# A change to a kernel

A Trainium2 kernel in raw Bass. Each change is traced through the code before it is run; then its result is given, and at the end why.

## The inputs

From the reference program:

~~~python
kernel_name = 'mk_seq_postln_d2_jaxref_r8_50f977'
~~~

The reference program's inputs, by name, type and shape:

~~~text
L0_attn_x: float32 [8, 512, 128]
L0_attn_Wq: float32 [128, 128]
L0_attn_Wm: float32 [128, 128]
L0_attn_W1: float32 [128, 256]
L0_attn_W2: float32 [256, 128]
L0_attn_g1: float32 [128]
L0_attn_b1: float32 [128]
L0_attn_g2: float32 [128]
L0_attn_b2: float32 [128]
L0_ffn_router_w: float32 [64, 128]
L0_ffn_w_gate: float32 [64, 128, 96]
L0_ffn_w_up: float32 [64, 128, 96]
L0_ffn_w_down: float32 [64, 96, 128]
L0_ffn_ws_gate_up: float32 [128, 192]
L0_ffn_ws_down: float32 [96, 128]
L1_attn_ln_w: float32 [128]
L1_attn_ln_b: float32 [128]
L1_attn_Wh: float32 [128, 512]
L1_attn_bh: float32 [512]
L1_attn_Wqk: float32 [128, 128]
L1_attn_bqk: float32 [128]
L1_attn_qk_w: float32 [4, 128]
L1_attn_qk_b: float32 [4, 128]
L1_attn_rel_table: float32 [32]
L1_attn_Wout: float32 [256, 128]
L1_attn_bout: float32 [128]
L1_ffn_Wg: float32 [8, 128]
L1_ffn_W1: float32 [8, 512, 128]
L1_ffn_b1: float32 [8, 512]
L1_ffn_Wo: float32 [128, 256]
L1_ffn_bo: float32 [128]
~~~

## The kernel

This version passes the check below. Parts that the changes do not touch are left out, as marked.

~~~python
import numpy as np
import concourse.bass as bass
from concourse import mybir
from contextlib import ExitStack
F32 = mybir.dt.float32
F32R = mybir.dt.float32r
I32 = mybir.dt.int32
U32 = mybir.dt.uint32
ALU = mybir.AluOpType
ACT = mybir.ActivationFunctionType
AX = mybir.AxisListType
P = 128
B, L, D = 8, 512, 128
T = B * L
NT = L // P
PAIRS = B // 2
EPS = 1e-5
H0, DH = 8, 16
ATTN_EPS = 1e-6
E0, K0N, F0, CAP = 64, 8, 96, 64
EP = E0 // 2
EP_EARLY = 12
ROW = D + E0
# ... lines 24 to 26 left out
G, HID, QK = 32, 256, 128
# ... lines 28 to 37 left out
def bcast_last(ap, n):
    shape = list(ap.shape) + [n]
    return ap.unsqueeze(len(shape) - 1).broadcast_to(shape)
def bcast_mid(ap, n):
    return ap.unsqueeze(1).broadcast_to([ap.shape[0], n, ap.shape[1]])
def bucket_runs():
# ... lines 44 to 53 left out
            runs[-1] = (runs[-1][0], runs[-1][1] + 1, b)
        else:
            runs.append((n, 1, b))
# ... lines 57 to 62 stand in the diff
        keep = {}
        def k(name, shape, dt=F32):
            keep[name] = sb("c_" + name, shape, dt)
# ... lines 66 to 79 left out
        self.setup_loaded = sem("c_setup_loaded")
        self.setup_skew = sem("c_setup_skew")
        self.setup_pool = sem("c_setup_pool")
        self.act_setup = sem("c_setup_act")
        self.setup_cols = sem("c_setup_cols")
        self.n_loads = 19
# ... lines 86 to 113 left out
    def setup_sync(self, sp):
# ... lines 115 to 125 left out
        assert len(loads) == self.n_loads
        for dst, src in loads:
            sp.dma_start(dst, src).then_inc(self.setup_loaded, 16)
    def setup_sync_skew(self, sp):
        k, G2 = self.k, 2 * G - 1
        sp.wait_ge(self.setup_pool, self.pool_ext)
# ... lines 132 to 137 stand in the diff
    def setup_pool_early(self, pool):
        g, k = self.nc.gpsimd, self.k
        c = [0]
        def chain(ins):
            c[0] += 1
            ins.then_inc(self.setup_pool, 1)
            pool.wait_ge(self.setup_pool, c[0])
        pool.wait_ge(self.setup_loaded, 16 * self.n_loads)
        chain(g.memset(k["ext"][:, :], 0.0))
        for n0, cnt, b in bucket_runs():
            for n in range(n0, n0 + cnt):
                ins = g.tensor_scalar(k["ext"][:, G - 1 + n:G + n], k["rel"][:, b:b + 1], BIAS_SCALE, None, ALU.mult)
        chain(ins)
        self.pool_ext = c[0]
        chain(g.memset(k["biasT"][:, :], MASKED))
        self.pool_masked = c[0]
        chain(g.memset(k["ltmask"][:, :], 0.0))
        for q in range(P // G - 1):
            chain(g.memset(k["ltmask"][q * G:(q + 1) * G, (q + 1) * G:P], 1.0))
        g.memset(k["one11"][:, :], 1.0)
        g.memset(k["mhalf"][:, :], -0.5)
        g.memset(k["eps"][:, :], EPS)
        chain(g.memset(k["ones_f"][:, :], 1.0))
        g.tensor_copy(k["ones"][:, :], k["ones_f"][:, :])
        g.iota(k["iota8"][:, :], pattern=[[1, E1]], base=0, channel_multiplier=0, allow_small_or_imprecise_dtypes=True)
        chain(g.memset(k["sel_f"][:, :, :], 0.0))
        for o in (0, E1):
            chain(g.affine_select(out=k["sel_f"][:, :, :], in_=k["sel_f"][:, :, :], compare_op=ALU.not_equal, fill=1.0, base=-o,
                                  pattern=[[-1, E1], [0, P]], channel_multiplier=1))
        chain(g.tensor_copy(k["sel"][:, :, :], k["sel_f"][:, :, :]))
        g.tensor_copy(k["bout_hi"][:, :], k["bout"][:, :, :].rearrange("o j d -> o (j d)"))
        chain(g.tensor_copy(k["bo_hi"][:, :], k["bo16"][:, :]))
        g.tensor_tensor(k["bout_lo"][:, :], k["bout"][:, :, :].rearrange("o j d -> o (j d)"), k["bout_hi"][:, :].bitcast(F32), ALU.subtract)
        chain(g.tensor_tensor(k["bo_lo"][:, :], k["bo16"][:, :], k["bo_hi"][:, :].bitcast(F32), ALU.subtract))
        self.pool_consts = c[0]
        self.pool_chain = chain
        self.pool_c = c
# ... lines 175 to 194 left out
    def setup_pe(self, pe):
        t, k, bank = self.nc.tensor, self.k, self.bank
        pe.wait_ge(self.setup_loaded, 16 * self.n_loads)
        pe.wait_ge(self.setup_pool, self.pool_consts)
# ... lines 199 to 209 left out
    def setup_act(self, act):
        a, k, bank = self.nc.scalar, self.k, self.bank
        act.wait_ge(self.setup_cols, 1)
        a.copy(k["cols"][:, :], bank[3][:, 0:NROWS])
        a.copy(k["woT"][:, :, :], bank[3][:, 128:128 + 2 * D].rearrange("p (h d) -> p h d", h=2)).then_inc(self.act_setup, 1)
        act.wait_ge(self.setup_cols, 2)
        a.copy(k["vb"][:, :], bank[7][0:1, 0:HID])
        a.copy(k["bcols"][:, :], bank[3][:, 0:3]).then_inc(self.act_setup, 1)
    @staticmethod
    def bodies(eng, body):
        body(eng, 0, 1, r=0)
        body(eng, 1, 0, r=1, a=0)
        body(eng, 0, 1, r=2, a=1, f=0)
# ... lines 223 to 226 left out
        body(eng, 1, 0, r=B - 1, a=B - 2, f=B - 3, t=B - 4)
        body(eng, 0, 1, a=B - 1, f=B - 2, t=B - 3)
        body(eng, 1, 0, f=B - 1, t=B - 2)
        body(eng, 0, 1, t=B - 1)
    def sync(self, sp):
# ... lines 232 to 234 left out
        for q in range(4):
            if q >= 2:
                sp.wait_ge(s["w1_mm"], 2 * (q - 1))
            dst = b[f"g{q % 2}"][:, :, :].rearrange("p h l -> p (h l)").rearrange("p (n d) -> p n d", d=D)
            sp.dma_start(dst, self.inputs["W1e"][2 * q:2 * q + 2].rearrange("e (c p) d -> p (e c) d", p=P)).then_inc(self.w1_loaded[q % 2], 16)
        def body(sp, ur, ua, r=None, a=None, f=None, t=None):
# ... lines 241 to 252 left out
    def store_out(self, sp, f, u):
        dst = self.out_view[f] if isinstance(f, int) else self.out_view[bass.ds(f, 1)].rearrange("o p j d -> (o p) j d")
        sp.dma_start(dst, self.b[f"outb{u}"][:, :].rearrange("p (j d) -> p j d", d=D)).then_inc(self.out_stored[u], 16)
    def pool(self, pool):
        g, b, s, k = self.nc.gpsimd, self.b, self.s, self.k
        def rstd(name, n, step, at, done):
            var = b["mv_" + name][:, :].rearrange("p (j t) -> p j t", t=2)[:, :, 1]
# ... lines 260 to 269 left out
        def body(pool, ur, ua, r=None, a=None, f=None, t=None):
# ... lines 271 to 293 left out
            if r is not None:
# ... lines 295 to 297 left out
                mv = b["mv_r"][:, :].rearrange("p (j t) -> p j t", t=2)
                var = mv[:, :, 1]
# ... lines 300 to 320 left out
    def act(self, act):
        a_, b, s, k, bank = self.nc.scalar, self.b, self.s, self.k, self.bank
        cols, SIG = k["cols"], ACT.Sigmoid
        X, Y, Z = bank[5], bank[6], bank[7]
# ... lines 325 to 391 left out
    def dve(self, dve):
        v, b, s, k, bank = self.nc.vector, self.b, self.s, self.k, self.bank
        cols = k["cols"]
        X, Y, Z = bank[5], bank[6], bank[7]
# ... lines 396 to 401 left out
        def stats(name, src, n):
            st = b["st_" + name][:, :].rearrange("p (j t) -> p j t", t=6)
            mv = b["mv_" + name][:, :].rearrange("p (j t) -> p j t", t=2)
# ... lines 405 to 412 left out
        def norm(name, dst, src, rs, done):
            mv = b["mv_" + name][:, :].rearrange("p (j t) -> p j t", t=2)
# ... lines 415 to 418 left out
        def prod(a, step, src, dst, bias=None):
# ... lines 420 to 425 left out
        def half(f, kk):
            e, h = divmod(kk, 2)
            dve.wait_ge(s["sig"], 16 * f + (kk + 1))
            dve.wait_ge(s["a_mm"], 16 * f + (kk + 1))
            if h == 0 and e >= 3:
                dve.wait_ge(s["acc"], 7 * f + (e - 2))
            if h == 0 and e < 2 and not first(f):
                dve.wait_ge(s["acc"], 7 * f + (e - 1))
            col = 21 + 4 * e + h
            v.scalar_tensor_tensor(out=b[f"g{e % 2}"][:, h, :], in0=bank[2 * (kk % 2) + 1][:, :], scalar=cols[:, col:col + 1],
                                   in1=b[f"sg{kk % 2}"][:, :], op0=ALU.add, op1=ALU.mult).then_inc(s["g"], 1)
        def weigh(f, uf, e):
            dve.wait_ge(s["g"], 16 * f + (2 * e + 2))
            dve.wait_ge(s["cb_mm"], 8 * f + (e + 1))
            dst = b[f"acc{uf}"] if e == 0 else b[f"g{e % 2}"]
# ... lines 441 to 462 left out
                ins = v.tensor_tensor(b["mask"][:, :], b["zap"][:, :], b["lgs"][:, :], ALU.not_equal)
# ... lines 464 to 558 left out
    def pe(self, pe):
        t, b, s, k, bank = self.nc.tensor, self.b, self.s, self.k, self.bank
        X, Y, Z = bank[5], bank[6], bank[7]
        ident = self.ident
        def split3(dst, w_hi, w_lo, x_hi, x_lo, start=True, stop=True):
# ... lines 564 to 593 left out
        def body(pe, ur, ua, r=None, a=None, f=None, t=None):
# ... lines 595 to 598 left out
            for q in range(2 * E1):
# ... lines 600 to 618 left out
                if t_ is not None and q == AT["out"]:
                    pe.wait_ge(s["acc"], 7 * t_ + 7)
                    cb, acc = b[f"combT{ua}"], b[f"acc{ua}"]
                    for j in range(NT):
                        tok = slice(j * P, (j + 1) * P)
                        dst = Y[:, j * D:(j + 1) * D]
# ... lines 625 to 629 left out
                if a is not None:
                    if q == AT["v"]:
                        pe.wait_ge(s["prod5"], 5 * a + 2)
                        for j in (2, 3, 0, 1):
                            if j == 0 and t_ is not None:
                                pe.wait_ge(s["y4"], t_ + 1)
                            dst = (Y, Z)[j // 2][:, (j % 2) * HID:(j % 2 + 1) * HID]
# ... lines 637 to 645 left out
                    if q == AT["sim"]:
# ... lines 647 to 654 left out
                        t.matmul(Z[:, 384:512], b["lk"][:, 2 * P:3 * P], b["lq"][:, 3 * P:L], start=True, stop=True).then_inc(s["off_mm"], 1)
                    if q == AT["off"]:
                        pe.wait_ge(s["t1"], a + 1)
                        t.matmul(X[:, 0:256], b["lk"][:, P:2 * P], b["lq"][:, 2 * P:L], start=True, stop=True).then_inc(s["off_mm"], 1)
# ... lines 659 to 684 left out
                    if q == AT["lg"]:
# ... lines 686 to 690 left out
                        ins.then_inc(s["lg_mm"], 1)
        self.bodies(pe, body)
def build(nc, x_in, Wq, Wm, W1, W2, g1, b1, g2, b2, router_w, w_gate, w_up, w_down, ws_gate_up, ws_down,
          ln_w, ln_b, Wh, bh, Wqk, bqk, qk_w, qk_b, rel_table, Wout, bout, Wg, W1e, b1e, Wo, bo, out):
    ctx = ExitStack()
    with ctx:
        def scope():
            return ExitStack()
        def sb(name, shape, dt=F32, where=ctx):
            return where.enter_context(nc.sbuf_tensor(name, shape, dt))
        def sem(name):
            return ctx.enter_context(nc.semaphore(name))
        table = nc.dram_tensor("token_rows", (T + 1, ROW), F32, kind="Internal").ap()
        contrib = nc.dram_tensor("routed_rows", (NKEY, D), F32, kind="Internal").ap()
        ident = sb("ident", [P, P])
# ... lines 706 to 711 left out
        C = StageC(nc, sb, sem, None)
        AB = scope()
        x1T_all = sb("x1T_all", [P, T], where=AB)
# ... lines 715 to 718 left out
        keyT = sb("keyT", [P, T // 2], where=AB)
# ... lines 720 to 732 left out
        A = scope()
# ... lines 734 to 737 left out
        rw_sb = sb("rw_sb", [E0, D], where=A)
        rwT = sb("rwT", [P, E0], where=A)
        g1_bc = sb("g1_bc", [P, D], where=A)
        g2_bc = sb("g2_bc", [P, D], where=A)
        b12_bc = sb("b12_bc", [P, 2, D], where=A)
        headmask = sb("headmask", [P, D + H0], where=A)
        reset = sb("reset", [P, NT * E0], where=A)
# ... lines 745 to 751 stand in the diff
            for name, cols in dict(x=NT * D, xT=L, feat=NT * D, e=NT * D, featT=L, hT=2 * L, r=NT * D,
                                   lg=NT * E0, zap=NT * E0, mask=NT * E0, ex=NT * E0, incl=NT * E0,
                                   stats=12 * NT, mv=4 * NT, rstd=2 * NT, stats3=6 * NT, mv3=2 * NT, rstd3=NT,
                                   z=NT * H0, kvm=D + H0, top=NT * 8, esum=NT, q=NT * (D + 4), xw=NT * ROW).items():
                s[name] = sb(f"{name}_{u}", [P, cols], where=A)
            s["x1T"] = s["hT"][:, 0:L]
            s["msg"], s["msgT"], s["m2T"], s["a1"], s["a2"] = s["e"], s["xT"], s["featT"], s["feat"], s["e"]
# ... lines 759 to 761 left out
        wgu_l = sb("wgu_late", [P, 2 * (EP - EP_EARLY), 2, F0], where=late)
        wd_l = sb("wd_late", [F0, 2 * (EP - EP_EARLY), D], where=late)
        late.close()
        AB.close()
        C.buffers(sb)
        bank = [ctx.enter_context(nc.psum_tensor(f"bank{k}", [P, 512], F32)) for k in range(8)]
# ... lines 768 to 774 stand in the diff
        x_loaded = [sem(f"x_loaded{u}") for u in range(2)]
        xw_stored = [sem(f"xw_stored{u}") for u in range(2)]
        gathered = [sem(f"gathered{m}") for m in range(8)]
        x_view = x_in.rearrange("b (j p) d -> b p j d", p=P)
        table_view = table[0:T, :].rearrange("(b j p) r -> b p j r", j=NT, p=P)
        zero_view = contrib.rearrange("(n p f) d -> n p (f d)", p=P, f=ZCOLS // D)
        NZ = NKEY * D // (P * ZCOLS)
        def tiles(ap, w=D):
            return ap.rearrange("p (j d) -> p j d", d=w)
        base_rows = base_all[:, :, :].rearrange("p b (j d) -> p b j d", d=D)
# ... lines 785 to 826 left out
        C.bank, C.ident, C.landing, C.base_all = bank, ident, landing, base_all
        C.rows_scattered, C.y_sb = s_["rows_scattered"], s_["y_sb"]
        C.skew = nc.dram_tensor("bias_rows", (G, 2 * G - 1), F32, kind="Internal").ap()
        C.contrib_view = contrib.rearrange("(b j p k) d -> b p j (k d)", j=NT, p=P, k=K0N)
        C.out_view = out.rearrange("b (j p) d -> b p j d", p=P)
        C.inputs = dict(Wq=Wq, ln_w=ln_w, ln_b=ln_b, Wh=Wh, bh=bh, Wqk=Wqk, bqk=bqk, qk_w=qk_w, qk_b=qk_b, rel_table=rel_table,
                        Wout=Wout, bout=bout, Wg=Wg, W1e=W1e, b1e=b1e, Wo=Wo, bo=bo)
        block = ctx.enter_context(nc.Block())
        @block.gpsimd
        def _(pool):
            g = nc.gpsimd
            count = [0]
            def chain(ins):
                count[0] += 1
                ins.then_inc(s_["pool_setup"], 1)
                pool.wait_ge(s_["pool_setup"], count[0])
# ... lines 843 to 852 left out
            g.affine_select(out=hi, in_=hi, compare_op=ALU.is_ge, fill=0.0, base=DH - 1, pattern=[[DH, H0]], channel_multiplier=-1).then_inc(s_["consts_ready"], 1)
            chain(g.memset(reset[:, :], 1.0))
            chain(g.memset(tiles(reset[:, :], E0)[:, :, 0:1], 0.0))
            for u in range(2):
                g.memset(tiles(S[u]["q"][:, :], D + 4)[:, :, D:D + 4], 1.0).then_inc(s_["consts_ready"], 1)
                g.iota(keyc[u][:, :], pattern=[[-K0N * P, NT], [0, E0]], base=NKEY + 1 - K0N * L * PAIRS * u, channel_multiplier=-K0N,
                       allow_small_or_imprecise_dtypes=True).then_inc(s_["consts_ready"], 1)
            g.memset(epsc[:, :], EPS)
            g.memset(mhalf[:, :], -0.5).then_inc(s_["consts_ready"], 1)
            pool.wait_ge(s_["weights_ready"], 16 * 11)
# ... lines 863 to 900 stand in the diff
                g.tensor_tensor(shs[u], sgs[u], sus[u], ALU.mult).then_inc(s_["sh_sb"], 1)
            def base_sum(b, n, u):
                pool.wait_ge(s_["ysh_sb"], n)
                dst = base_all[:, b, :] if isinstance(b, int) else base_all[:, bass.ds(b, 1), :].rearrange("p o d -> p (o d)")
                g.tensor_tensor(dst, dst, yss[u], ALU.add).then_inc(s_["base_sb"], 1)
            for u in range(2):
                pool.wait_ge(xw_stored[u], 32 * PAIRS + 16)
# ... lines 908 to 917 left out
            pool.wait_ge(s_["x1T_kept"], B)
            pool.wait_ge(s_["base_sb"], B)
            pool.wait_ge(s_["zeros_written"], 16 * (NZ + 1))
            for m in range(EP):
                if m >= 8:
                    pool.wait_ge(gathered[m % 8], 16 * (m // 8))
                g.indirect_dma_start(rows_all[:, m * ROW:(m + 1) * ROW], None, table,
                                     bass.IndirectOffsetOnAxis(ap=tok_row[:, m:m + 1], axis=0)).then_inc(gathered[m % 8], 16)
# ... lines 926 to 932 left out
        def _(sp):
            for u in range(2):
                sp.dma_start(tiles(S[u]["x"][:, :]), x_view[PAIRS * u]).then_inc(x_loaded[u], 16)
# ... lines 936 to 940 left out
            for dst, src in smalls:
                sp.dma_start(dst, src).then_inc(s_["weights_ready"], 16)
            C.setup_sync(sp)
            sp.wait_ge(s_["zero_tile"], 1)
# ... lines 945 to 975 stand in the diff
            act.dma_start(wd_e[:, :, :], w_down[0:n].rearrange("e p f -> p e f")).then_inc(s_["early_weights"], 16)
            act.wait_ge(s_["zero_tile"], 1)
# ... lines 978 to 1029 stand in the diff
                n = KL // 2
                act.dma_start(wgu_l[:, k:k + n, 0, :], w_gate[e0:e0 + n].rearrange("e p f -> p e f")).then_inc(s_["late_weights"], 16)
                act.dma_start(wgu_l[:, k:k + n, 1, :], w_up[e0:e0 + n].rearrange("e p f -> p e f")).then_inc(s_["late_weights"], 16)
                act.dma_start(wd_l[:, k:k + n, :], w_down[e0:e0 + n].rearrange("e p f -> p e f")).then_inc(s_["late_weights"], 16)
            C.setup_act(act)
            act.wait_ge(s_["zeros_written"], 16 * (NZ + 1))
            def shared_up(n, u):
                act.wait_ge(s_["sg_mm"], n)
                a.activation(sgs[u], bank[4 * u][0:F0, :], ACT.Silu)
                a.copy(sus[u], bank[4 * u + 1][0:F0, :]).then_inc(s_["su_sb"], 1)
            def shared_down(n, u):
                act.wait_ge(s_["ysh_mm"], n)
                a.copy(yss[u], bank[4 * u + 2][:, :]).then_inc(s_["ysh_sb"], 1)
# ... lines 1043 to 1051 left out
            for m in range(EP):
                act.wait_ge(s_["xgT_mm"], m + 1)
                a.copy(xgT[m % 2][:, :], bank[m % 2][:, 0:P]).then_inc(s_["xgT_sb"], 1)
# ... lines 1055 to 1057 left out
            C.act(act)
        @block.vector
        def _(dve):
            v = nc.vector
            v.memset(landing(), 0.0).then_inc(s_["keyT_mm"], 1)
            v.memset(landing(), 0.0).then_inc(s_["keyT_sb"], 1)
# ... lines 1064 to 1090 stand in the diff
                    mv = tiles(s["mv"][:, :], 2)
                    for k in range(2):
# ... lines 1093 to 1095 left out
                    dve.wait_ge(s_["st1"], n)
                    v.memset(landing(), 0.0)
# ... lines 1098 to 1105 stand in the diff
                        for j in range(NT):
# ... lines 1107 to 1113 stand in the diff
                    dve.wait_ge(s_["xr2"], n)
                    for k, src in enumerate(("a1", "a2")):
                        for j in range(NT):
                            c = slice(j * D, (j + 1) * D)
                            ins = v.scalar_tensor_tensor(out=s["r"][:, c], in0=s[src][:, c], scalar=s["rstd"][:, NT * k + j:NT * k + j + 1],
# ... lines 1119 to 1124 stand in the diff
                        ins = v.bn_stats(st[:, j, :], s["r"][:, j * D:(j + 1) * D])
                    ins.then_inc(s_["st3"], 1)
                    dve.wait_ge(s_["st3"], n)
                    v.memset(landing(), 0.0)
# ... lines 1129 to 1135 stand in the diff
                    dve.wait_ge(xw_stored[u], 32 * i + 16)
# ... lines 1137 to 1144 stand in the diff
                    for j in range(NT):
                        ins = v.max(top[:, j, :], lg[:, j, :])
                    ins.then_inc(s_["pick_step"], 1)
                    dve.wait_ge(s_["pick_step"], 3 * n - 2)
                    v.tensor_tensor(tiles(s["ex"][:, :], E0), lg, bcast_last(top[:, :, 0], E0), ALU.subtract).then_inc(s_["d_sb"], 1)
                    for j in range(NT):
                        ins = v.match_replace(tiles(s["zap"][:, :], E0)[:, j, :], top[:, j, :], lg[:, j, :], NEG)
                    ins.then_inc(s_["pick_step"], 1)
                    dve.wait_ge(s_["pick_step"], 3 * n - 1)
# ... lines 1154 to 1161 stand in the diff
                    dve.wait_ge(s_["soft_step"], 3 * n - 2)
                    v.tensor_reduce(s["esum"][:, :], tiles(s["ex"][:, :], E0), AX.X, ALU.add).then_inc(s_["soft_step"], 1)
                    dve.wait_ge(s_["soft_step"], 3 * n - 1)
# ... lines 1165 to 1170 stand in the diff
                ins.then_inc(s_["round_done"], 1)
                dve.wait_ge(s_["round_done"], rounds[0])
            dve.wait_ge(s_["keyT_sb"], PAIRS + 1)
            for r in range(CAP // 8):
                step(v.max(cand[:, 8 * r:8 * r + 8], keyT[:, :]))
                if r < CAP // 8 - 1:
                    step(v.match_replace(keyT[:, :], cand[:, 8 * r:8 * r + 8], keyT[:, :], 0.0))
# ... lines 1178 to 1183 left out
            v.tensor_scalar(slot_key[:, :], slot_key[:, :], -1.0, float(NKEY), ALU.mult, ALU.add).then_inc(s_["slots_sb"], 1)
# ... lines 1185 to 1190 left out
            for m in range(EP):
# ... lines 1192 to 1194 left out
                v.tensor_tensor(hexp[m % 2][:, :], sil[m % 2][:, :], bank[2 + m % 2][0:F0, P:2 * P], ALU.mult).then_inc(s_["hexp_sb"], 1)
# ... lines 1196 to 1200 left out
        def _(pe):
            t = nc.tensor
            def transposes(dst, src, w=D):
                for j in range(NT):
                    ins = t.transpose(dst[:, j * P:(j + 1) * P], src[:, j * w:j * w + P], ident[:, :])
                return ins
            pe.wait_ge(s_["consts_ready"], 8)
# ... lines 1208 to 1233 stand in the diff
                        ft = s["featT"][:, j * P:(j + 1) * P]
# ... lines 1235 to 1278 stand in the diff
                xs = x1T_all[:, b * L:(b + 1) * L] if isinstance(b, int) else x1T_all[:, bass.ds(b * L, L)]
                t.matmul(bank[4 * u][0:F0, :], wsgu_sb[:, 0:F0], xs, start=True, stop=True)
# ... lines 1281 to 1286 left out
            pe.wait_ge(s_["x1T_kept"], B)
# ... lines 1288 to 1297 left out
            pe.wait_ge(s_["ysh_sb"], B)
            t.transpose(bank[6][0:CAP, 0:E0], slot_key[:, :], ident[0:E0, 0:E0]).then_inc(s_["slotT_mm"], 1)
            pe.wait_ge(s_["early_weights"], 16 * 3)
            for m in range(EP + 2):
                if m == EP_EARLY:
                    pe.wait_ge(s_["late_weights"], 16 * 12)
                if m < EP:
                    pe.wait_ge(gathered[m % 8], 16 * (m // 8 + 1))
                    t.transpose(bank[m % 2][:, 0:P], rows_all[:, m * ROW:m * ROW + D], ident[:, :]).then_inc(s_["xgT_mm"], 1)
# ... lines 1307 to 1329 left out
~~~

## The check

Each version is built for the chip and then run in the instruction-level simulator with its race detector on. The run must end, and the outputs must be finite and agree with the reference within bounds. A version can fail by a data race, a semaphore race, a deadlock, NaN or inf, wrong values, a read of memory that it has not written, or a refusal by the build. The simulator fills memory that was never written with NaN and refuses most reads of bytes that still belong to an earlier tile. The race detector takes semaphore waits and drains, with what follows from them, as order. Queue order serves between TensorE's matmuls and transposes, except in the row-tile case below; on another engine it does not order a compute instruction's write after an earlier compute instruction's read, whatever the distance. It also counts as data races, when nothing orders them, two engines on one PSUM bank and 32-partition quadrant, reads included; two matmuls from different row tiles of one tiling mode into one bank and quadrant; and two Pool instructions in which different Q7 cores both read or both write the same 16 partitions, the cores being counted from each operand's start partition. A wait on an engine's compute instruction covers its earlier compute instructions. Most reads of SBUF or PSUM bytes last written under another tensor's name are refused, padding included.

## Change 1, to the kernel above

~~~diff
--- before.py
+++ after.py
@@ -57,6 +57,14 @@
     return runs
 def first(f):
     return isinstance(f, int) and f == 0
+def stage_a(eng, half):
+    half(eng, p1=(0, 0))
+    half(eng, p1=(0, 1), p2=(0, 0))
+    with eng.Fori(0, PAIRS - 1) as i:
+        half(eng, p1=(i + 1, 0), p2=(i, 1))
+        half(eng, p1=(i + 1, 1), p2=(i + 1, 0), keys=i)
+    half(eng, p2=(PAIRS - 1, 1))
+    half(eng, keys=PAIRS - 1)
 class StageC:
     def __init__(self, nc, sb, sem, region):
         self.nc = nc
@@ -132,6 +140,7 @@
         for j in range(G):
             sp.dma_start(self.skew[j:j + 1, :], k["ext"][0:1, 0:G2]).then_inc(self.setup_skew, 16)
         sp.wait_ge(self.setup_skew, 16 * G)
+        sp.wait_ge(self.setup_pool, self.pool_masked)
         src = bass.AP(tensor=self.skew.tensor, offset=G - 1, ap=[[G2 - 1, G], [1, G]])
         for q in range(P // G):
             sp.dma_start(k["biasT"][q * G:(q + 1) * G, q * G:(q + 1) * G], src).then_inc(self.setup_skew, 16)
@@ -745,7 +754,7 @@
         mhalf = sb("mhalf", [P, 2 * NT], where=A)
         epsc = sb("epsc", [P, 2 * NT], where=A)
         keyc = [sb(f"keyc{u}", [P, NT * E0], where=A) for u in range(2)]
-        keys = sb("keys", [P, NT, 2, E0], where=A)
+        keys_sb = sb("keys", [P, NT, 2, E0], where=A)
         S = []
         for u in range(2):
             s = {}
@@ -768,7 +777,7 @@
         names = """consts_ready weights_ready zero_tile zeros_written xT_mm xT_sb q_mm negq eq feat_sb featT_mm kv_mm featT_sb kvm_sb
         num_mm z_step msg_sb msgT_mm msgT_sb m2T_mm m2T_sb hT_mm hT1_sb mlp_mm st1 mv1 var_eps rstd1
         xr1 xr2 centred r_step st3 mv3 rstd3 x1_sb x1T_mm x1T_sb x1T_kept lg_mm lg_sb pick_step soft_step
-        d_sb ex_sb w_sb incl_sb ka_sb key_sb keyT_mm keyT_sb rwT_mm rwT_sb pool_setup late_weights early_weights
+        d_sb ex_sb w_sb incl_sb ka_sb key_sb keyc_sb keyT_mm keyT_sb rwT_mm rwT_sb pool_setup late_weights early_weights
         round_done slots_sb slotT_mm slot_index sg_mm su_sb sh_sb ysh_mm ysh_sb base_sb
         xgT_mm xgT_sb gu_mm sil_sb hexp_sb y_mm y_sb rows_scattered""".split()
         s_ = {n: sem(n) for n in names}
@@ -863,38 +872,42 @@
             g.tensor_tensor(b12_bc[:, 0, :], b12_bc[:, 0, :], b12_bc[:, 1, :], ALU.add).then_inc(s_["consts_ready"], 1)
             pool.wait_ge(s_["consts_ready"], 8)
             C.setup_pool_early(pool)
-            with pool.Fori(0, PAIRS) as i:
-                for u in range(2):
+            def half(pool, p1=None, p2=None, keys=None):
+                if p2:
+                    i, u = p2
+                    s, n = S[u], 2 * i + (u + 1)
+                    pool.wait_ge(s_["mv1"], n)
+                    var = tiles(s["mv"][:, :], 2)[:, :, 1]
+                    g.tensor_tensor(s["rstd"][:, :], var, epsc[:, :], ALU.add).then_inc(s_["var_eps"], 1)
+                    pool.wait_ge(s_["var_eps"], 2 * n - 1)
+                    g.tensor_tensor(s["rstd"][:, :], s["rstd"][:, :], mhalf[:, :], ALU.pow).then_inc(s_["rstd1"], 1)
+                    pool.wait_ge(s_["mv3"], n)
+                    var = tiles(s["mv3"][:, :], 2)[:, :, 1]
+                    g.tensor_tensor(s["rstd3"][:, :], var, epsc[:, 0:NT], ALU.add).then_inc(s_["var_eps"], 1)
+                    pool.wait_ge(s_["var_eps"], 2 * n)
+                    g.tensor_tensor(s["rstd3"][:, :], s["rstd3"][:, :], mhalf[:, 0:NT], ALU.pow).then_inc(s_["rstd3"], 1)
+                if p1:
+                    i, u = p1
                     s, n = S[u], 2 * i + (u + 1)
                     pool.wait_ge(x_loaded[u], 16 * i + 16)
                     g.tensor_tensor(s["r"][:, :], s["x"][:, :], s["x"][:, :], ALU.add).then_inc(s_["xr1"], 1)
                     pool.wait_ge(s_["xr1"], n)
                     g.tensor_tensor(tiles(s["r"][:, :]), tiles(s["r"][:, :]), bcast_mid(b12_bc[:, 0, :], NT), ALU.add).then_inc(s_["xr2"], 1)
-                for u in range(2):
-                    s, n = S[u], 2 * i + (u + 1)
-                    pool.wait_ge(s_["mv1"], n)
-                    var = tiles(s["mv"][:, :], 2)[:, :, 1]
-                    g.tensor_tensor(s["rstd"][:, :], var, epsc[:, :], ALU.add).then_inc(s_["var_eps"], 1)
-                    pool.wait_ge(s_["var_eps"], 4 * i + (u + 1))
-                    g.tensor_tensor(s["rstd"][:, :], s["rstd"][:, :], mhalf[:, :], ALU.pow).then_inc(s_["rstd1"], 1)
-                for u in range(2):
-                    s, n = S[u], 2 * i + (u + 1)
-                    pool.wait_ge(s_["mv3"], n)
-                    var = tiles(s["mv3"][:, :], 2)[:, :, 1]
-                    g.tensor_tensor(s["rstd3"][:, :], var, epsc[:, 0:NT], ALU.add).then_inc(s_["var_eps"], 1)
-                    pool.wait_ge(s_["var_eps"], 4 * i + (u + 3))
-                    g.tensor_tensor(s["rstd3"][:, :], s["rstd3"][:, :], mhalf[:, 0:NT], ALU.pow).then_inc(s_["rstd3"], 1)
-                for u in range(2):
+                if p2:
+                    i, u = p2
                     s, n = S[u], 2 * i + (u + 1)
                     pool.wait_ge(s_["x1T_sb"], n)
-                    g.tensor_copy(x1T_all[:, bass.ds(i * L + u * (T // 2), L)], S[u]["x1T"]).then_inc(s_["x1T_kept"], 1)
+                    seq = i + PAIRS * u
+                    kept = x1T_all[:, seq * L:(seq + 1) * L] if isinstance(i, int) else x1T_all[:, bass.ds(i * L + u * (T // 2), L)]
+                    g.tensor_copy(kept, s["x1T"]).then_inc(s_["x1T_kept"], 1)
                     pool.wait_ge(s_["incl_sb"], n)
                     g.tensor_tensor(s["incl"][:, :], keyc[u][:, :], s["incl"][:, :], ALU.subtract).then_inc(s_["ka_sb"], 1)
-                    g.tensor_scalar(keyc[u][:, :], keyc[u][:, :], float(-K0N * L), None, ALU.add)
                     pool.wait_ge(s_["ka_sb"], n)
                     pool.wait_ge(s_["keyT_mm"], i + 1)
-                    g.tensor_tensor(keys[:, :, u, :], tiles(s["incl"][:, :], E0), tiles(s["mask"][:, :], E0), ALU.mult).then_inc(s_["key_sb"], 1)
-                    pool.wait_ge(s_["key_sb"], n)
+                    g.tensor_tensor(keys_sb[:, :, u, :], tiles(s["incl"][:, :], E0), tiles(s["mask"][:, :], E0), ALU.mult).then_inc(s_["key_sb"], 1)
+                    g.tensor_scalar(keyc[u][:, :], keyc[u][:, :], float(-K0N * L), None, ALU.add).then_inc(s_["keyc_sb"], 1)
+                    pool.wait_ge(s_["keyc_sb"], n)
+            stage_a(pool, half)
             C.setup_pool_late(pool)
             def shared_product(n, u):
                 pool.wait_ge(s_["su_sb"], n)
@@ -945,31 +958,32 @@
             sp.dma_start(table[T:T + 1, :], zeros[0:1, 0:ROW]).then_inc(s_["zeros_written"], 16)
             for k in range(2 * (PAIRS - 1), NZ):
                 sp.dma_start(zero_view[k], zeros).then_inc(s_["zeros_written"], 16)
+            def load_next(i, u):
+                sp.wait_ge(s_["xT_mm"], 2 * i + u + 1)
+                sp.wait_ge(s_["xr1"], 2 * i + u + 1)
+                sp.dma_start(tiles(S[u]["x"][:, :]), x_view[bass.ds(i + (PAIRS * u + 1), 1)].rearrange("o p j d -> (o p) j d")).then_inc(x_loaded[u], 16)
+            def store(i, u, at):
+                xw = tiles(S[u]["xw"][:, :], ROW)
+                sp.wait_ge(s_["x1_sb"], 2 * i + u + 1)
+                sp.wait_ge(s_["w_sb"], 2 * i + u + 1)
+                sp.dma_start(table_view[at].rearrange("o p j d -> (o p) j d"), xw).then_inc(xw_stored[u], 16)
+                sp.dma_start(base_rows[:, at].rearrange("p o j d -> p (o j) d"), xw[:, :, 0:D]).then_inc(xw_stored[u], 16)
             with sp.Fori(0, PAIRS - 1) as i:
-                for u in range(2):
-                    sp.wait_ge(s_["xT_mm"], 2 * i + u + 1)
-                    sp.wait_ge(s_["xr1"], 2 * i + u + 1)
-                    sp.dma_start(tiles(S[u]["x"][:, :]), x_view[bass.ds(i + (PAIRS * u + 1), 1)].rearrange("o p j d -> (o p) j d")).then_inc(x_loaded[u], 16)
+                load_next(i, 0)
                 for k in range(2):
                     sp.dma_start(zero_view[bass.ds(2 * i + k, 1)].rearrange("o p f -> (o p) f"), zeros).then_inc(s_["zeros_written"], 16)
-                for u in range(2):
-                    sp.wait_ge(s_["x1_sb"], 2 * i + u + 1)
-                    sp.wait_ge(s_["w_sb"], 2 * i + u + 1)
-                    xw = tiles(S[u]["xw"][:, :], ROW)
-                    sp.dma_start(table_view[bass.ds(i + PAIRS * u, 1)].rearrange("o p j d -> (o p) j d"), xw).then_inc(xw_stored[u], 16)
-                    sp.dma_start(base_rows[:, bass.ds(i + PAIRS * u, 1)].rearrange("p o j d -> p (o j) d"), xw[:, :, 0:D]).then_inc(xw_stored[u], 16)
-            for u in range(2):
-                sp.wait_ge(s_["x1_sb"], 2 * (PAIRS - 1) + u + 1)
-                sp.wait_ge(s_["w_sb"], 2 * (PAIRS - 1) + u + 1)
-                xw = tiles(S[u]["xw"][:, :], ROW)
-                sp.dma_start(table_view[PAIRS - 1 + PAIRS * u], xw).then_inc(xw_stored[u], 16)
-                sp.dma_start(base_rows[:, PAIRS - 1 + PAIRS * u], xw[:, :, 0:D]).then_inc(xw_stored[u], 16)
+                load_next(i, 1)
+                store(i, 0, bass.ds(i, 1))
+                store(i, 1, bass.ds(i + PAIRS, 1))
+            store(PAIRS - 1, 0, slice(PAIRS - 1, PAIRS))
+            store(PAIRS - 1, 1, slice(2 * PAIRS - 1, 2 * PAIRS))
             C.setup_sync_skew(sp)
             C.sync(sp)
         @block.scalar
         def _(act):
             a = nc.scalar
             act.wait_ge(s_["weights_ready"], 16 * 11)
+            act.wait_ge(C.setup_loaded, 16 * C.n_loads)
             n = 2 * EP_EARLY
             act.dma_start(wgu_e[:, :, 0, :], w_gate[0:n].rearrange("e p f -> p e f")).then_inc(s_["early_weights"], 16)
             act.dma_start(wgu_e[:, :, 1, :], w_up[0:n].rearrange("e p f -> p e f")).then_inc(s_["early_weights"], 16)
@@ -978,52 +992,49 @@
             act.wait_ge(s_["rwT_mm"], 1)
             a.copy(rwT[:, :], bank[2][:, 0:E0]).then_inc(s_["rwT_sb"], 1)
             act.wait_ge(s_["consts_ready"], 8)
-            with act.Fori(0, PAIRS) as i:
-                for u in range(2):
-                    n = 2 * i + (u + 1)
+            def half(act, p1=None, p2=None, keys=None):
+                if p1:
+                    i, u = p1
+                    s, n = S[u], 2 * i + (u + 1)
                     act.wait_ge(s_["xT_mm"], n)
-                    a.copy(S[u]["xT"][:, :], bank[4 * u][:, :]).then_inc(s_["xT_sb"], 1)
-                for u in range(2):
-                    s, n = S[u], 2 * i + (u + 1)
+                    a.copy(s["xT"][:, :], bank[4 * u][:, :]).then_inc(s_["xT_sb"], 1)
                     act.wait_ge(s_["q_mm"], n)
                     a.activation(s["e"][:, :], bank[4 * u + 1][:, :], ACT.Relu, scale=-1.0).then_inc(s_["negq"], 1)
                     a.copy(tiles(s["q"][:, :], D + 4)[:, :, 0:D], tiles(bank[4 * u + 1][:, :]))
                     act.wait_ge(s_["negq"], n)
                     a.activation(s["e"][:, :], s["e"][:, :], ACT.Exp, scale=-1.0).then_inc(s_["eq"], 1)
-                for u in range(2):
-                    s, n = S[u], 2 * i + (u + 1)
+                if keys is not None:
+                    act.wait_ge(s_["keyT_mm"], keys + 2)
+                    dst = keyT[:, keys * L:(keys + 1) * L] if isinstance(keys, int) else keyT[:, bass.ds(keys * L, L)]
+                    a.copy(dst, bank[3][:, :]).then_inc(s_["keyT_sb"], 1)
+                if p1:
                     act.wait_ge(s_["featT_mm"], n)
                     a.copy(s["featT"][:, :], bank[4 * u][:, :]).then_inc(s_["featT_sb"], 1)
-                for u in range(2):
-                    s, n = S[u], 2 * i + (u + 1)
                     act.wait_ge(s_["msgT_mm"], n)
                     a.copy(s["msgT"][:, :], bank[4 * u][:, :]).then_inc(s_["msgT_sb"], 1)
-                for u in range(2):
-                    s, n = S[u], 2 * i + (u + 1)
+                if p2:
+                    v, m = p2[1], 2 * p2[0] + (p2[1] + 1)
+                    act.wait_ge(s_["x1T_mm"], m)
+                    a.copy(S[v]["x1T"], bank[4 * v][:, :]).then_inc(s_["x1T_sb"], 1)
+                if p1:
                     act.wait_ge(s_["m2T_mm"], n)
                     a.copy(s["m2T"][:, :], bank[4 * u + 2][:, :]).then_inc(s_["m2T_sb"], 1)
-                for u in range(2):
-                    s, n = S[u], 2 * i + (u + 1)
+                if p2:
+                    act.wait_ge(s_["lg_mm"], m)
+                    a.copy(S[v]["lg"][:, :], bank[4 * v + 1][:, 0:NT * E0]).then_inc(s_["lg_sb"], 1)
+                if p1:
                     act.wait_ge(s_["hT_mm"], n)
+                    if not first(i):
+                        act.wait_ge(s_["x1T_kept"], n - 2)
                     a.activation(s["hT"][:, 0:L], bank[4 * u][:, :], ACT.Relu)
                     a.activation(s["hT"][:, L:2 * L], bank[4 * u + 3][:, :], ACT.Relu).then_inc(s_["hT1_sb"], 1)
-                for u in range(2):
-                    n = 2 * i + (u + 1)
-                    act.wait_ge(s_["x1T_mm"], n)
-                    a.copy(S[u]["x1T"], bank[4 * u][:, :]).then_inc(s_["x1T_sb"], 1)
-                for u in range(2):
-                    s, n = S[u], 2 * i + (u + 1)
-                    act.wait_ge(s_["lg_mm"], n)
-                    a.copy(s["lg"][:, :], bank[4 * u + 1][:, 0:NT * E0]).then_inc(s_["lg_sb"], 1)
-                for u in range(2):
-                    s, n = S[u], 2 * i + (u + 1)
-                    act.wait_ge(s_["d_sb"], n)
-                    a.activation(s["ex"][:, :], s["ex"][:, :], ACT.Exp).then_inc(s_["ex_sb"], 1)
-                act.wait_ge(s_["keyT_mm"], i + 2)
-                a.copy(keyT[:, bass.ds(i * L, L)], bank[3][:, :]).then_inc(s_["keyT_sb"], 1)
+                if p2:
+                    act.wait_ge(s_["d_sb"], m)
+                    a.activation(S[v]["ex"][:, :], S[v]["ex"][:, :], ACT.Exp).then_inc(s_["ex_sb"], 1)
+            stage_a(act, half)
             for u in range(2):
                 act.wait_ge(xw_stored[u], 32 * PAIRS + 16)
-            act.wait_ge(s_["key_sb"], B)
+            act.wait_ge(s_["keyc_sb"], B)
             KL = EP - EP_EARLY
             for k in range(0, 2 * KL, KL // 2):
                 e0 = 2 * EP_EARLY + k
@@ -1064,27 +1075,9 @@
             for u in range(2):
                 v.memset(landing(), 0.0).then_inc(xw_stored[u], 16)
             dve.wait_ge(s_["consts_ready"], 8)
-            with dve.Fori(0, PAIRS) as i:
-                for u in range(2):
-                    s, n = S[u], 2 * i + (u + 1)
-                    dve.wait_ge(s_["eq"], n)
-                    v.scalar_tensor_tensor(out=s["feat"][:, :], in0=bank[4 * u + 1][:, :], scalar=0.0, in1=s["e"][:, :],
-                                           op0=ALU.max, op1=ALU.add).then_inc(s_["feat_sb"], 1)
-                for u in range(2):
-                    s, n = S[u], 2 * i + (u + 1)
-                    dve.wait_ge(s_["kv_mm"], n)
-                    v.tensor_tensor(s["kvm"][:, 0:D], bank[4 * u + 2][:, 0:D], headmask[:, 0:D], ALU.mult)
-                    v.tensor_scalar(s["kvm"][:, D:D + H0], headmask[:, D:D + H0], bank[4 * u + 2][:, D:D + 1], None, ALU.mult).then_inc(s_["kvm_sb"], 1)
-                for u in range(2):
-                    s, n = S[u], 2 * i + (u + 1)
-                    dve.wait_ge(s_["num_mm"], n)
-                    v.tensor_scalar(s["z"][:, :], bank[4 * u + 2][:, 256:256 + NT * H0], ATTN_EPS, None, ALU.add).then_inc(s_["z_step"], 1)
-                    dve.wait_ge(s_["z_step"], 2 * n - 1)
-                    v.reciprocal(s["z"][:, :], s["z"][:, :]).then_inc(s_["z_step"], 1)
-                    dve.wait_ge(s_["z_step"], 2 * n)
-                    v.tensor_tensor(s["msg"][:, :].rearrange("p (a c) -> p a c", c=DH), bank[4 * u + 1][:, :].rearrange("p (a c) -> p a c", c=DH),
-                                    bcast_last(s["z"][:, :], DH), ALU.mult).then_inc(s_["msg_sb"], 1)
-                for u in range(2):
+            def half(dve, p1=None, p2=None, keys=None):
+                if p2:
+                    i, u = p2
                     s, n = S[u], 2 * i + (u + 1)
                     dve.wait_ge(s_["mlp_mm"], n)
                     st = tiles(s["stats"][:, :], 6)
@@ -1098,8 +1091,6 @@
                     for k in range(2 * NT):
                         ins = v.bn_aggr(mv[:, k, :], st[:, k, :])
                     ins.then_inc(s_["mv1"], 1)
-                for u in range(2):
-                    s, n = S[u], 2 * i + (u + 1)
                     mv = tiles(s["mv"][:, :], 2)
                     dve.wait_ge(s_["mv1"], n)
                     for k, dst, gain in ((0, "a1", g1_bc), (1, "a2", g2_bc)):
@@ -1107,7 +1098,14 @@
                             ins = v.scalar_tensor_tensor(out=s[dst][:, j * D:(j + 1) * D], in0=bank[4 * u + 1 + k][:, j * D:(j + 1) * D],
                                                          scalar=mv[:, NT * k + j, 0:1], in1=gain[:, :], op0=ALU.subtract, op1=ALU.mult)
                     ins.then_inc(s_["centred"], 1)
-                for u in range(2):
+                if p1:
+                    i, u = p1
+                    s, n = S[u], 2 * i + (u + 1)
+                    dve.wait_ge(s_["eq"], n)
+                    v.scalar_tensor_tensor(out=s["feat"][:, :], in0=bank[4 * u + 1][:, :], scalar=0.0, in1=s["e"][:, :],
+                                           op0=ALU.max, op1=ALU.add).then_inc(s_["feat_sb"], 1)
+                if p2:
+                    i, u = p2
                     s, n = S[u], 2 * i + (u + 1)
                     dve.wait_ge(s_["centred"], n)
                     dve.wait_ge(s_["rstd1"], n)
@@ -1119,6 +1117,15 @@
                                                          in1=s["r"][:, c], op0=ALU.mult, op1=ALU.add)
                         ins.then_inc(s_["r_step"], 1)
                         dve.wait_ge(s_["r_step"], 2 * n - 1 + k)
+                if p1:
+                    i, u = p1
+                    s, n = S[u], 2 * i + (u + 1)
+                    dve.wait_ge(s_["kv_mm"], n)
+                    v.tensor_tensor(s["kvm"][:, 0:D], bank[4 * u + 2][:, 0:D], headmask[:, 0:D], ALU.mult)
+                    v.tensor_scalar(s["kvm"][:, D:D + H0], headmask[:, D:D + H0], bank[4 * u + 2][:, D:D + 1], None, ALU.mult).then_inc(s_["kvm_sb"], 1)
+                if p2:
+                    i, u = p2
+                    s, n = S[u], 2 * i + (u + 1)
                     v.memset(landing(), 0.0)
                     st, mv = tiles(s["stats3"][:, :], 6), tiles(s["mv3"][:, :], 2)
                     for j in range(NT):
@@ -1129,7 +1136,18 @@
                     for j in range(NT):
                         ins = v.bn_aggr(mv[:, j, :], st[:, j, :])
                     ins.then_inc(s_["mv3"], 1)
-                for u in range(2):
+                if p1:
+                    i, u = p1
+                    s, n = S[u], 2 * i + (u + 1)
+                    dve.wait_ge(s_["num_mm"], n)
+                    v.tensor_scalar(s["z"][:, :], bank[4 * u + 2][:, 256:256 + NT * H0], ATTN_EPS, None, ALU.add).then_inc(s_["z_step"], 1)
+                    dve.wait_ge(s_["z_step"], 2 * n - 1)
+                    v.reciprocal(s["z"][:, :], s["z"][:, :]).then_inc(s_["z_step"], 1)
+                    dve.wait_ge(s_["z_step"], 2 * n)
+                    v.tensor_tensor(s["msg"][:, :].rearrange("p (a c) -> p a c", c=DH), bank[4 * u + 1][:, :].rearrange("p (a c) -> p a c", c=DH),
+                                    bcast_last(s["z"][:, :], DH), ALU.mult).then_inc(s_["msg_sb"], 1)
+                if p2:
+                    i, u = p2
                     s, n = S[u], 2 * i + (u + 1)
                     mv, xw = tiles(s["mv3"][:, :], 2), tiles(s["xw"][:, :], ROW)
                     dve.wait_ge(s_["rstd3"], n)
@@ -1137,8 +1155,6 @@
                     for j in range(NT):
                         ins = v.tensor_scalar(xw[:, j, 0:D], s["r"][:, j * D:(j + 1) * D], mv[:, j, 0:1], s["rstd3"][:, j:j + 1], ALU.subtract, ALU.mult)
                     ins.then_inc(s_["x1_sb"], 1)
-                for u in range(2):
-                    s, n = S[u], 2 * i + (u + 1)
                     dve.wait_ge(s_["lg_sb"], n)
                     v.memset(landing(), 0.0)
                     lg, top = tiles(s["lg"][:, :], E0), tiles(s["top"][:, :], 8)
@@ -1154,8 +1170,6 @@
                     v.tensor_tensor(s["mask"][:, :], s["zap"][:, :], s["lg"][:, :], ALU.not_equal).then_inc(s_["pick_step"], 1)
                     dve.wait_ge(s_["pick_step"], 3 * n)
                     v.tensor_tensor_scan(s["incl"][:, :], reset[:, :], s["mask"][:, :], 0.0, ALU.mult, ALU.add).then_inc(s_["incl_sb"], 1)
-                for u in range(2):
-                    s, n = S[u], 2 * i + (u + 1)
                     xw = tiles(s["xw"][:, :], ROW)
                     dve.wait_ge(s_["ex_sb"], n)
                     v.tensor_tensor(s["ex"][:, :], s["ex"][:, :], s["mask"][:, :], ALU.mult).then_inc(s_["soft_step"], 1)
@@ -1165,6 +1179,7 @@
                     v.reciprocal(s["esum"][:, :], s["esum"][:, :]).then_inc(s_["soft_step"], 1)
                     dve.wait_ge(s_["soft_step"], 3 * n)
                     v.tensor_tensor(xw[:, :, D:ROW], tiles(s["ex"][:, :], E0), bcast_last(s["esum"][:, :], E0), ALU.mult).then_inc(s_["w_sb"], 1)
+            stage_a(dve, half)
             rounds = [0]
             def step(ins):
                 rounds[0] += 1
@@ -1208,26 +1223,28 @@
             pe.wait_ge(s_["weights_ready"], 16 * 11)
             t.transpose(bank[2][:, 0:E0], rw_sb[:, :], ident[0:E0, 0:E0]).then_inc(s_["rwT_mm"], 1)
             pe.wait_ge(s_["rwT_sb"], 1)
-            with pe.Fori(0, PAIRS) as i:
-                for u in range(2):
+            def half(pe, p1=None, p2=None, keys=None):
+                if p1:
+                    i, u = p1
+                    s, n = S[u], 2 * i + (u + 1)
                     pe.wait_ge(x_loaded[u], 16 * i + 16)
-                    transposes(bank[4 * u], S[u]["x"]).then_inc(s_["xT_mm"], 1)
-                for u in range(2):
-                    s, n = S[u], 2 * i + (u + 1)
+                    transposes(bank[4 * u], s["x"]).then_inc(s_["xT_mm"], 1)
                     pe.wait_ge(s_["xT_sb"], n)
                     for j in range(NT):
                         ins = t.matmul(bank[4 * u + 1][:, j * D:(j + 1) * D], s["xT"][:, j * P:(j + 1) * P], Wq_sb[:, :], start=True, stop=True)
                     ins.then_inc(s_["q_mm"], 1)
-                for u in range(2):
-                    s, n = S[u], 2 * i + (u + 1)
+                if keys is not None:
+                    pe.wait_ge(s_["key_sb"], 2 * keys + 2)
+                    for j in range(NT):
+                        ins = t.transpose(bank[3][:, j * P:(j + 1) * P], keys_sb[:, j, :, :].rearrange("p u e -> p (u e)"), ident[:, :])
+                    ins.then_inc(s_["keyT_mm"], 1)
+                if p1:
                     pe.wait_ge(s_["feat_sb"], n)
                     transposes(bank[4 * u], s["feat"]).then_inc(s_["featT_mm"], 1)
                     for j in range(NT):
                         ins = t.matmul(bank[4 * u + 2][:, 0:D + 1], s["feat"][:, j * D:(j + 1) * D], s["q"][:, j * (D + 4):j * (D + 4) + D + 1],
                                        start=(j == 0), stop=(j == NT - 1))
                     ins.then_inc(s_["kv_mm"], 1)
-                for u in range(2):
-                    s, n = S[u], 2 * i + (u + 1)
                     pe.wait_ge(s_["featT_sb"], n)
                     pe.wait_ge(s_["kvm_sb"], n)
                     for j in range(NT):
@@ -1235,44 +1252,35 @@
                         t.matmul(bank[4 * u + 1][:, j * D:(j + 1) * D], ft, s["kvm"][:, 0:D], start=True, stop=True)
                         ins = t.matmul(bank[4 * u + 2][:, 256 + j * H0:256 + (j + 1) * H0], ft, s["kvm"][:, D:D + H0], start=True, stop=True)
                     ins.then_inc(s_["num_mm"], 1)
-                for u in range(2):
-                    s, n = S[u], 2 * i + (u + 1)
                     pe.wait_ge(s_["msg_sb"], n)
                     transposes(bank[4 * u], s["msg"]).then_inc(s_["msgT_mm"], 1)
-                for u in range(2):
-                    s, n = S[u], 2 * i + (u + 1)
+                if p2:
+                    v, m = p2[1], 2 * p2[0] + (p2[1] + 1)
+                    pe.wait_ge(s_["x1_sb"], m)
+                    transposes(bank[4 * v], S[v]["xw"], ROW).then_inc(s_["x1T_mm"], 1)
+                if p1:
                     pe.wait_ge(s_["msgT_sb"], n)
                     t.matmul(bank[4 * u + 2][:, :], Wm_sb[:, :], s["msgT"][:, :], start=True, stop=True).then_inc(s_["m2T_mm"], 1)
+                if p2:
+                    pe.wait_ge(s_["x1T_sb"], m)
+                    for j in range(NT):
+                        ins = t.matmul(bank[4 * v + 1][:, j * E0:(j + 1) * E0], S[v]["x1T"][:, j * P:(j + 1) * P], rwT[:, :], start=True, stop=True)
+                    ins.then_inc(s_["lg_mm"], 1)
+                if p1:
                     for j in range(NT):
                         t.matmul(bank[4 * u + 1][:, j * D:(j + 1) * D], s["msgT"][:, j * P:(j + 1) * P], Wm_sb[:, :], start=True, stop=True)
-                pe.wait_ge(s_["keyT_sb"], i + 1)
-                for u in range(2):
-                    s, n = S[u], 2 * i + (u + 1)
                     pe.wait_ge(s_["m2T_sb"], n)
+                    if u == 0 and not first(i):
+                        pe.wait_ge(s_["keyT_sb"], i)
                     t.matmul(bank[4 * u][:, :], W1_sb[:, 0:D], s["m2T"][:, :], start=True, stop=True)
                     t.matmul(bank[4 * u + 3][:, :], W1_sb[:, D:2 * D], s["m2T"][:, :], start=True, stop=True).then_inc(s_["hT_mm"], 1)
-                for u in range(2):
-                    s, n = S[u], 2 * i + (u + 1)
                     pe.wait_ge(s_["hT1_sb"], n)
                     for j in range(NT):
                         for h in range(2):
                             ins = t.matmul(bank[4 * u + 2][:, j * D:(j + 1) * D], s["hT"][:, h * L + j * P:h * L + (j + 1) * P], W2_sb[:, h, :],
                                            start=(h == 0), stop=(h == 1))
                     ins.then_inc(s_["mlp_mm"], 1)
-                for u in range(2):
-                    s, n = S[u], 2 * i + (u + 1)
-                    pe.wait_ge(s_["x1_sb"], n)
-                    transposes(bank[4 * u], s["xw"], ROW).then_inc(s_["x1T_mm"], 1)
-                for u in range(2):
-                    n = 2 * i + (u + 1)
-                    pe.wait_ge(s_["x1T_sb"], n)
-                    for j in range(NT):
-                        ins = t.matmul(bank[4 * u + 1][:, j * E0:(j + 1) * E0], S[u]["x1T"][:, j * P:(j + 1) * P], rwT[:, :], start=True, stop=True)
-                    ins.then_inc(s_["lg_mm"], 1)
-                pe.wait_ge(s_["key_sb"], 2 * i + 2)
-                for j in range(NT):
-                    ins = t.transpose(bank[3][:, j * P:(j + 1) * P], keys[:, j, :, :].rearrange("p u e -> p (u e)"), ident[:, :])
-                ins.then_inc(s_["keyT_mm"], 1)
+            stage_a(pe, half)
             pe.wait_ge(s_["keyT_sb"], PAIRS + 1)
             C.setup_pe(pe)
             def shared_up(b, u):
~~~

### Trace

**Step 1. Inventory.**
- `stage_a`: two prologue halves, `Fori(0, 3)` with two halves, two tail halves. p2 trails p1 by one half and the key transposes trail further.
- `setup_sync_skew`: adds a wait on `setup_pool` ≥ `pool_masked`.
- `keys` becomes `keys_sb`; semaphore `keyc_sb` is added.
- Pool: body split into p2 / p1 / p2, with the keyc update after the key product.
- SP: `load_next` and `store` helpers, loads and stores reordered.
- ACT: extra `setup_loaded` wait, interleaved half, new `x1T_kept` wait, final wait on `keyc_sb`.
- DVE: p2 and p1 sections alternate.
- PE: interleaved half; keys into `bank[3]`, guarded by `keyT_sb`.

**Step 2. Schedule by numbers.** With n = 2i+u+1, the halves are: p1 n=1; p1 n=2 with p2 n=1; trip 0: p1 3 / p2 2, then p1 4 / p2 3 / keys 0; trip 1: 5/4, then 6/5/keys 1; trip 2: 7/6, then 8/7/keys 2; tail: p2 8, then keys 3. All eight n and four key sets occur once, in order, so counters such as `2 * n - 1` on `var_eps`, `3 * n - 2` on `pick_step` and `2 * n - 1 + k` on `r_step` run without gaps. The old `4 * i + (u + 3)` pairing is replaced consistently.

**Step 3. Do the engines block each other within a half?** Write P for p1 and Q for p2.
- PE: P x, q; keys; P feat, kv, num, msgT; Q x1T; P m2T; Q lg; P hT, mlp.
- ACT: P xT, negq, eq; keys; P featT, msgT; Q x1T; P m2T; Q lg; P hT; Q ex.
- DVE: Q centred; P feat; Q r; P kvm; Q mv3; P msg; Q x1, lg, incl, w.
- Pool: Q rstd1, rstd3; P xr; Q kept, ka, key.

DVE's `rstd1` and `rstd3` waits meet Pool's first section, and its `xr2` n was made a half earlier. Pool's `mv3` wait needs DVE's P kvm, which needs nothing that Pool issues after that wait. PE's `x1_sb` comes after `msg_sb`, matching DVE's order; ACT copies msgT, x1T, m2T, lg as PE makes them. No cycle.

**Step 4. SP against the loop.** `load_next(i+1, 0)` sits behind `store(i, 1)`, which waits `w_sb` ≥ 2i+2. That is p2 (i,1), trip i's first half, whose p1 (i+1,0) needs only `load_next(i, 0)`. The second half's p1 needs `load_next(i, 1)`, ahead of both stores. p1 (i+2,0) is in the next trip. The last stores wait for 7 and 8. Each load waits both readers of x, `xT_mm` and `xr1`, at the same n. `slice(3, 4)` and `slice(7, 8)` keep the `o` axis the rearrange names.

**Step 5. Bank 3.** It holds u=0's second hT and the keys. In the keys half p1 has u=1 and p2 has u=0, so bank 3 is otherwise idle; its earlier ACT read closed on PE's `hT1_sb` wait for n=2i+3. The next writer is p1 (L+1, 0), waiting `keyT_sb` ≥ L+1. DVE's setup memset supplies 1 and keys k brings it to k+2. Trip 0 needs 1; trip 1 needs 2, from keys 0; trip 2 needs 3. ACT's first increment needs a PE transpose issued after PE's wait for 1, so different increments cannot meet that wait. Tail: ACT waits `keyT_mm` ≥ 5 = 1 + 4.

**Step 6. keys_sb and keyc.** Pool's write for (i+1,0) waits `keyT_mm` ≥ i+2, meaning keys i has been read. PE transposes those early in the same half after `key_sb` ≥ 2i+2 from the preceding half, so this resolves. keyc is rewritten after `pool.wait_ge(s_["ka_sb"], n)`, and `keyc_sb` is waited before the next read. All Pool operands here start at partition 0.

**Step 7. Other banks between p2 n and p1 n+2.** Bank 4u: PE waited `x1T_sb` n before lg. Bank 4u+1: ACT reads lg without a direct PE wait; q n+2 waits `xT_sb` n+2, a later ACT instruction, which covers the lg copy. Bank 4u+2: DVE's reads precede `x1_sb` n, which PE waited. DVE's feat read waits `eq`, after ACT's q copy. Bank 4u+1 receives msg only after PE's `msg_sb` wait.

**Step 8. SBUF aliases.** `x1T` is `hT[:, 0:L]`: Pool's copy of n may outlive ACT, and hT n+2 waits `x1T_kept` n, while PE's lg read precedes `hT_mm` n+2. `a2`/`msg` is `e`: ACT's negq n+2 waits `q_mm`, behind PE's `x1_sb` n, behind DVE's r steps. `a1` is `feat`: DVE waited `r_step` 2n. Could Pool's xr1 n+2 overwrite r while DVE normalises n? Pool passed `x1T_sb` n beforehand, so no.

**Step 9. mask and incl, the least direct case.** DVE writes mask and incl for n+2 while Pool may still read them for n. DVE waited `rstd3` n+1 one half earlier. Pool issues that after key n, and a wait on an engine's compute instruction covers its earlier compute instructions. Is ex n+2 written over the unread w operand n? `xw_stored[u]` ≥ 32i+16 comes first, and SP issued that store after `w_sb` n. z n+2 follows `num_mm`, behind `msg_sb` n. mv is closed by `centred` and, for Pool's read, by `rstd1`; stats and top are closed by `mv1` and `pick_step`.

**Step 10. After the loop.** Late weights overlay A. ACT has passed `keyT_mm` 5, waits both `xw_stored` and `keyc_sb` ≥ 8; that covers PE's key read, the xw stores and Pool's last keyc write. PE waits `keyT_sb` ≥ 5 before `setup_pe`, covering ACT's bank reads.

**Step 11. Added setup waits and indices.** `pool_masked` is set while the Pool block is emitted, before the SP block, and follows the `biasT` memset. SP issues the setup loads without needing ACT, so ACT's extra wait ends. `seq * L` equals i·512 + u·2048. keyT's top slice ends at 2048 = T//2. The body of `landing` is left out, and p2 is now emitted four times instead of two, so its capacity cannot be counted here.

**Step 12. Weighing.** No printed path fails. The riskiest access is DVE's rewrite of mask and incl, closed by `dve.wait_ge(s_["rstd3"], n)` of the intervening half; next is bank 3, closed by `pe.wait_ge(s_["keyT_sb"], i)`. The remaining doubt is the unseen `landing`. The forecast is a pass.

Verdict before the run: it passes the check (chance of passing: 85 in 100).

### Result

The version passed the check.

## Why change 1 passed

A near version failed with a data race:

~~~text
RaceCondition: Single-core race (core 0)
WRITE(c_biasT) without proper synchronization with prior op WRITE(c_biasT) which is Pool instruction #136, but this WRITE is only synchronized with Pool instructions through #135. The current op is SDMA packets on HWDGE queue of SP (qSPDynamicHW) engines 0,1,2,3,4,5,6,7,8,9,10,11,12,13,14,15 (#95 on engine 0).
Prior Instruction I-247 :  PL Memset wait:S[c_setup_pool]>=2 out=[dt.float32@c_biasT_set:[[128, 128], [1, 128]]] mode=Const constant=4048155338  update:S[c_setup_pool]++1
[cut]
~~~

From that version to this one:

~~~diff
--- before.py
+++ after.py
@@ -141,4 +141,5 @@
             sp.dma_start(self.skew[j:j + 1, :], k["ext"][0:1, 0:G2]).then_inc(self.setup_skew, 16)
         sp.wait_ge(self.setup_skew, 16 * G)
+        sp.wait_ge(self.setup_pool, self.pool_masked)
         src = bass.AP(tensor=self.skew.tensor, offset=G - 1, ap=[[G2 - 1, G], [1, G]])
         for q in range(P // G):
@@ -871,4 +872,5 @@
             g.tensor_tensor(b12_bc[:, 0, :], b12_bc[:, 0, :], b12_bc[:, 1, :], ALU.add).then_inc(s_["consts_ready"], 1)
             pool.wait_ge(s_["consts_ready"], 8)
+            C.setup_pool_early(pool)
             def half(pool, p1=None, p2=None, keys=None):
                 if p2:
@@ -907,5 +909,4 @@
                     pool.wait_ge(s_["keyc_sb"], n)
             stage_a(pool, half)
-            C.setup_pool_early(pool)
             C.setup_pool_late(pool)
             def shared_product(n, u):
@@ -983,4 +984,5 @@
             a = nc.scalar
             act.wait_ge(s_["weights_ready"], 16 * 11)
+            act.wait_ge(C.setup_loaded, 16 * C.n_loads)
             n = 2 * EP_EARLY
             act.dma_start(wgu_e[:, :, 0, :], w_gate[0:n].rearrange("e p f -> p e f")).then_inc(s_["early_weights"], 16)
~~~

The place most easily broken is `biasT`. Pool fills it with `chain(g.memset(k["biasT"][:, :], MASKED))`, and SP then writes its diagonal blocks by DMA. `pool_ext` is 2 and is recorded just before that memset, so `sp.wait_ge(self.setup_pool, self.pool_ext)` does not cover it. The wait on the skew DMAs adds nothing about it.

The near version called `setup_pool_early` after `stage_a` and had no later wait. Its message fits: the memset waits for `c_setup_pool` >= 2 and is Pool instruction #136, while the DMA is ordered only through #135.

Here `sp.wait_ge(self.setup_pool, self.pool_masked)` waits for 3, the memset's own increment. Calling `C.setup_pool_early(pool)` before `stage_a` also orders it. SP's last stores wait for `w_sb` 8, which follows Pool's `rstd3`, issued after the setup. SP's `xr1` waits in `load_next` are on Pool instructions after the setup as well. The kernel before the change had no wait for `pool_masked` and relied on the early call alone. Each repair alone is not run.

The deciding rule, from the check, is that a wait on an engine's compute instruction covers its earlier compute instructions, never its later ones. The loop holds through waits such as `act.wait_ge(s_["x1T_kept"], n - 2)` and PE's `keyT_sb` wait.

On a chip. No chip run of this version is shown, and a pass in the simulator leaves that open.

The trace in hindsight. The forecast was right. Steps 5 to 9 decided the loop, and their counts recompute: four key sets, `keyT_sb` needs of 1, 2 and 3, and a final `keyT_mm` of 5. Step 11 noted that `pool_masked` "follows the `biasT` memset" but did not say that `pool_ext`, at 2, stops one increment short, nor that SP's final `w_sb` wait also orders the memset. Step 12 therefore ranked mask, incl and bank 3 as the riskiest and left `biasT` out. Step 11's doubt about `landing` rested on left-out lines; the pass settles it for the simulator.

To carry over. When a setup routine moves past a loop or gains a new consumer, compare the semaphore value waited for with the increment of every instruction that touches the buffer. A wait on an earlier step of the same chain does not cover a later memset.
